# A change to a kernel

A Trainium2 kernel in raw Bass. Each change is traced through the code before it is run; then its result is given, and at the end why.

## The inputs

From the reference program:

~~~python
kernel_name = 'mk_sandwich_d1_jaxref_r8_91a45b'
~~~

The reference program's inputs, by name, type and shape:

~~~text
L0_attn_hidden_states: float32 [4, 512, 512]
L0_attn_q_codes: int32 [512, 4096]
L0_attn_q_scales: float32 [4, 4096]
L0_attn_k_codes: int32 [512, 1024]
L0_attn_k_scales: float32 [4, 1024]
L0_attn_v_codes: int32 [512, 1024]
L0_attn_v_scales: float32 [4, 1024]
L0_attn_o_codes: int32 [4096, 512]
L0_attn_o_scales: float32 [32, 512]
L0_ffn_gate_w: int32 [1376, 512]
L0_ffn_gate_s: float32 [1376]
L0_ffn_up_w: int32 [1376, 512]
L0_ffn_up_s: float32 [1376]
L0_ffn_down_w: int32 [512, 1376]
L0_ffn_down_s: float32 [512]
~~~

## The kernel

This version passes the check below. Parts that the changes do not touch are left out, as marked.

~~~python
import math
from contextlib import ExitStack
import concourse.bass as bass
from concourse import mybir
F32 = mybir.dt.float32
F16 = mybir.dt.float16
I32 = mybir.dt.int32
BF16 = mybir.dt.bfloat16
ALU = mybir.AluOpType
ACT = mybir.ActivationFunctionType
AX = mybir.AxisListType.X
P = 128
NB, S, D = 4, 512, 512
NH, NKV, HD = 32, 8, 128
GS = 128
HG = NH // NKV
KT = D // P
TT = S // P
NT = NB * TT
UNITS = NKV * NB
QW, KW = HG * HD, HD
GW = QW + 2 * KW
DFF = 1376
FT = -(-DFF // P)
FLAST = DFF - (FT - 1) * P
CHUNKS = GW // P
CROWS = NKV * CHUNKS
EXACT = 0
TINY = 1e-30
EPS = 1e-5
X_UP = 16.0
W_UP = 1024.0
P_UP = 4096.0
O_UP = 16.0
H_DOWN = 1.0 / 16.0
QK_UP = 16.0
SCORE_SCALE = float(HD) ** -0.5 / (QK_UP * QK_UP)
MASKED = 2.0 ** 30
NO_MINIMUM = 3.0e38
EXP_UP = math.log(P_UP)
GROUPS = ((3,), (2,), (1, 0))
ORDER = (3, 2, 1, 0)
NG = len(GROUPS)
DONE = (1, 2, 4)
S_AT = {3: (0, 0), 2: (1, 0), 1: (2, 0), 0: (2, 256)}
P_AT = {3: 0, 2: 512, 1: 896, 0: 1152}
PW = 1280
BLOCKS = PW // P
RING = 4
FULL = (("K", "Q0"), ("Q1",), ("Q2", "V"), ("Q3",))
LAST = (("Y0",), ("Y1",), ("Y2", "X0"), ("Y3", "X1"))
START = ("K", "Q0", "Q1", "Q2", "V", "Q3")
ROPED = tuple(piece for piece in START if piece != "V")
def slot_sequence(pieces):
    return pieces[:1] + ("O0", "O1", "O2") + pieces[1:] + ("O3",)
def sequence(slots):
    return tuple(x for pieces in slots for x in slot_sequence(pieces))
ENTRIES = len(sequence(FULL))
def place(slots, h, name):
    return sum(len(slot_sequence(p)) for p in slots[:h]) + slot_sequence(slots[h]).index(name)
def bank_of(U_parity, e):
    return (ENTRIES * U_parity + e) % RING
def pieces_before(U):
    return len(START) * (U + 1)
def outs_before(U):
    return HG * KT * U - 3 * KT
def made(U, r, h, slots):
    return [(U + 1, 1 - r, piece, bank_of(r, place(slots, h, piece)), pieces_before(U) + START.index(piece) + 1)
            for piece in slots[h] if piece[0] in "KVQ"]
def made_before(U, r, h, slots):
    return made(U, r, h - 1, slots) if h else made(U - 1, 1 - r, HG - 1, FULL)
def made_two_before(U, r, h, slots):
    return made(U, r, h - 2, slots) if h > 1 else made(U - 1, 1 - r, HG - 2 + h, FULL)
def rope_index(V, piece):
    return len(ROPED) * V + ROPED.index(piece)
ROPE_BUF = {"K": 0, "Q0": 1, "Q1": 2, "Q2": 0, "Q3": 2}
BUF_USERS = {buf: tuple(piece for piece in ROPED if ROPE_BUF[piece] == buf) for buf in range(3)}
def swaps_landed(V, piece):
    users = BUF_USERS[ROPE_BUF[piece]]
    return 32 * (len(users) * V + users.index(piece) + 1)
def buffer_before(V, piece):
    users = BUF_USERS[ROPE_BUF[piece]]
    at = users.index(piece)
    return rope_index(V, users[at - 1]) + 1 if at else rope_index(V - 1, users[-1]) + 1
def after(eng, sem, value):
    if isinstance(value, int) and value <= 0:
        return
    eng.wait_ge(sem, value)
def flat(ap):
    return ap.rearrange("p a w -> p (a w)")
def layer(nc, x, w_codes, w_scales, o_codes, o_scales,
          gate_t, gate_s, up_t, up_s, down_t, down_s, cos_t, sin_t, ident_in, mask_in,
          head_scales, keep_in, scratch, out):
    ctx = ExitStack()
    with ctx:
        def sem(name):
            return ctx.enter_context(nc.semaphore(name))
        def psum(name, shape):
            return ctx.enter_context(nc.psum_tensor(name, shape, F32))
        def sb(name, shape, dt, where=ctx):
            return where.enter_context(nc.sbuf_tensor(name, shape, dt))
        ps_s = psum("ps_s", [P, 3, 512])
        ps_o = psum("ps_o", [P, 512])
        ps_p = psum("ps_p", [P, RING, 512])
        gu_bank = [ps_s[:, 0, :], ps_s[:, 1, :], ps_s[:, 2, :], ps_o[:, :]]
        row_bank = [ps_p[:, 2, :], ps_p[:, 3, :], ps_o[:, :]]
        turn_bank = [ps_p[:, 2, :], ps_p[:, 3, :]]
        y = sb("y", [P, NB, KT, S], F32)
        x_hi = sb("x_hi", [P, KT, NB * S], F16)
        x_lo = sb("x_lo", [P, KT, NB * S], F16)
        ffn_w = sb("ffn_w", [P, 2 * KT * DFF + FT * D], F16)
        gate_w = ffn_w[:, 0:KT * DFF].rearrange("p (k f) -> p k f", k=KT)
        up_w = ffn_w[:, KT * DFF:2 * KT * DFF].rearrange("p (k f) -> p k f", k=KT)
        down_w = ffn_w[:, 2 * KT * DFF:].rearrange("p (k d) -> p k d", k=FT)
        pts = ffn_w[:, 2 * KT * DFF:2 * KT * DFF + 4 * PW].rearrange("p (b k q) -> p b k q", k=BLOCKS, q=P)
        pt_hi, pt_lo = pts[:, 0:2, :, :], pts[:, 2:4, :, :]
        xs = ffn_w[:, 0:2 * NT * D].bitcast(F32).rearrange("p (t d) -> p t d", d=D)
        gate_f = sb("gate_f", [P, FT], F32)
        up_f = sb("up_f", [P, FT], F32)
        ident = sb("ident", [P, P], F32)
        stats = sb("stats", [P, 4, 6], F32)
        mv = sb("mv", [P, 4, 2], F32)
        ve = sb("ve", [P, 4], F32)
        rstd = sb("rstd", [P, 4], F32)
        minus_half = sb("minus_half", [P, 4], F32)
        swap = sb("swap", [P, 3, S], F32)
        rot = sb("rot", [P, 3, S], F32)
        xres, xn = swap, rot
        att = ctx.enter_context(ExitStack())
        w_hi = sb("w_hi", [P, 2 * KT, GW], F16, att)
        w_lo = sb("w_lo", [P, 2 * KT, GW], F16, att)
        wo = sb("wo", [P, 2 * HG, D], F16, att)
        w_code = sb("w_code", [P, 2, GW], I32, att)
        w_scale = sb("w_scale", [P, 2, GW], F32, att)
        o_code = sb("o_code", [P, D], I32, att)
        wo_scale = sb("wo_scale", [P, NH, KT], F32, att)
        k_hi = sb("k_hi", [P, 2, S], F16, att)
        k_lo = sb("k_lo", [P, 2, S], F16, att)
        v_hi = sb("v_hi", [P, 2, S], F16, att)
        v_lo = sb("v_lo", [P, 2, S], F16, att)
        q_hi = sb("q_hi", [P, HG, S], F16, att)
        q_lo = sb("q_lo", [P, HG, S], F16, att)
        other = sb("other", [P, 3, S], F32, att)
        prob = sb("prob", [P, 2, PW], F32, att)
        p_hi = sb("p_hi", [P, PW], F16, att)
# ... lines 146 to 253 left out
        def rows_of(t):
            return y[:, t // TT, :, (t % TT) * P:(t % TT + 1) * P]
        def w_product(n):
            return prob[:, n % 2, 0:GW] if isinstance(n, int) and n < KT else w_scale[:, n % 2, :]
        block = ctx.enter_context(nc.Block())
        @block.sync
        def _(sp):
            def load_x(b):
                sp.dma_start(xs[:, b * TT:(b + 1) * TT, :],
                             x[b].rearrange("(t p) d -> p t d", p=P)).then_inc(x_in[b], 16)
            def load_code(n, buf):
                G, k = (n >> 2) & (NKV - 1), n & (KT - 1)
                sp.dma_start(w_code[:, buf, :],
                             w_codes[bass.ds(G, 1), bass.ds(k * P, P), :].rearrange("a p w -> p (a w)")
                             ).then_inc(w_in[buf], 16)
            def load_scale(n, buf):
                G, k = (n >> 2) & (NKV - 1), n & (KT - 1)
                sp.dma_start(w_scale[:, buf, :],
                             scratch[bass.ds(k, 1), bass.ds(G, 1), :].rearrange("k a w -> (k a) w").to_broadcast([P, GW])
                             ).then_inc(w_in[buf], 16)
            def load_w(n, buf):
                if n < KT + 2:
                    after(sp, w_prod, n - 1)
                else:
                    sp.wait_ge(w_lod, n - 1)
                sp.sem_inc(sp_passed)
                load_code(n, buf)
                load_scale(n, buf)
            def load_o(m):
                after(sp, o_cent, m)
                sp.sem_inc(sp_passed)
                H = m & (NH - 1)
                sp.dma_start(o_code[:, :], o_codes[bass.ds(H * P, P), :]).then_inc(o_in, 16)
            def swap_halves(V, vpar, piece):
                buf = ROPE_BUF[piece]
                after(sp, rot_sum, buffer_before(V, piece))
                sp.sem_inc(sp_passed)
                sp.wait_ge(other_done, rope_index(V, piece) + 1)
                sp.sem_inc(sp_passed)
                sp.dma_start(swap[0:64, buf, :], other[64:128, buf, :]).then_inc(swap_in[buf], 16)
                sp.dma_start(swap[64:128, buf, :], other[0:64, buf, :]).then_inc(swap_in[buf], 16)
            def turn_p_hi(n, hp):
                after(sp, oq_ps, n - 1)
                sp.sem_inc(sp_passed)
                sp.wait_ge(p_hid, n + 1)
                sp.sem_inc(sp_passed)
                sp.dma_start_transpose(pt_hi[:, hp, :, :], p_hi[:, :]).then_inc(pt_hi_in, 16)
            def turn_p_lo(n, hp):
                sp.wait_ge(p_lod, n + 1)
                sp.sem_inc(sp_passed)
                sp.dma_start_transpose(pt_lo[:, hp, :, :], p_lo[:, :]).then_inc(pt_lo_in, 16)
            def turn_o(n, hp):
                after(sp, o_ps, (n - 1) * KT)
                sp.sem_inc(sp_passed)
                sp.wait_ge(oq_lod, n + 1)
                sp.sem_inc(sp_passed)
                sp.dma_start_transpose(ot[:, hp, :, :], flat(o_parts[:, :, :])).then_inc(ot_in, 16)
# ... lines 311 to 342 left out
            def load_res(t):
                after(sp, m_res, t - 1)
                sp.dma_start(xres[:, t % 2, :], x[t // TT, (t % TT) * P:(t % TT + 1) * P, :]).then_inc(res_in[t % 2], 16)
            def unit(U, r, slots=FULL, first=False, more=True, last=False):
                for h in range(HG):
                    n = U * HG + h
                    if first and h == 0:
                        swap_halves(0, 0, "Q3")
                    else:
                        for V, vpar, piece, bank, taken in made_before(U, r, h, slots):
                            if piece != "V":
                                swap_halves(V, vpar, piece)
                    turn_p_hi(n, h % 2)
                    turn_p_lo(n, h % 2)
                    if not (first and h < 2):
                        turn_o(n - 2, h % 2)
                    if first:
                        load_o(h + 1)
                    elif h == 0 and not last:
                        load_o(U + HG)
                    if h == 3 and more:
                        load_w(U + 6, r)
                    if last:
                        if h == 0:
                            sp.wait_ge(rot_sum, len(ROPED) * UNITS)
                        load_res(h)
# ... lines 369 to 388 left out
        def _(pool):
# ... lines 390 to 392 left out
            def rstd_batch(b):
                pool.wait_ge(ln_ve, b + 1)
                pool.tensor_tensor(rstd[:, :], ve[:, :], minus_half[:, :], ALU.pow).then_inc(ln_rstd, 1)
            def rope_add(V, vpar, piece, taken):
                buf = ROPE_BUF[piece]
                pool.wait_ge(piece_dve, taken)
                pool.sem_inc(pool_passed)
                pool.wait_ge(swap_in[buf], swaps_landed(V, piece))
                pool.sem_inc(pool_passed)
                pool.tensor_tensor(rot[:, buf, :], rot[:, buf, :], swap[:, buf, :], ALU.add).then_inc(rot_sum, 1)
            def rope_low(V, vpar, piece):
                buf = ROPE_BUF[piece]
                hi, lo = (k_hi[:, vpar, :], k_lo[:, vpar, :]) if piece == "K" else \
                    (q_hi[:, int(piece[1]), :], q_lo[:, int(piece[1]), :])
                pool.wait_ge(rot_hi, rope_index(V, piece) + 1)
                pool.sem_inc(pool_passed)
                pool.tensor_tensor(lo, rot[:, buf, :], hi, ALU.subtract).then_inc(rot_lo, 1)
            def p_low(n, hp):
                after(pool, pt_lo_in, 16 * n)
                pool.sem_inc(pool_passed)
                pool.wait_ge(p_hid, n + 1)
                pool.sem_inc(pool_passed)
                pool.tensor_tensor(p_lo[:, :], prob[:, hp, :], p_hi[:, :], ALU.subtract).then_inc(p_lod, 1)
            def o_low(n):
                after(pool, ot_in, 16 * n)
                pool.sem_inc(pool_passed)
                pool.wait_ge(oq_hid, n + 1)
                pool.sem_inc(pool_passed)
                pool.tensor_tensor(o_lo, o_f[:, :], o_hi, ALU.subtract).then_inc(oq_lod, 1)
            def dequant(n, buf):
                pool.wait_ge(w_in[buf], 32 * ((n >> 1) + 1))
                pool.sem_inc(pool_passed)
                centred = w_code[:, buf, :].bitcast(F32)
                pool.tensor_scalar(centred, w_code[:, buf, :], -8.0, W_UP, ALU.add, ALU.mult).then_inc(w_centred, 1)
                pool.wait_ge(w_centred, n - KT)
                pool.sem_inc(pool_passed)
                pool.tensor_tensor(w_product(n), centred, w_scale[:, buf, :], ALU.mult).then_inc(w_prod, 1)
            def start_rope(piece):
                rope_add(0, 0, piece, START.index(piece) + 1)
            for b in range(NB):
                pool.memset(y[:, b, :, :], 0.0).then_inc(y_zero, 1)
# ... lines 434 to 445 left out
            def power(q):
                pool.wait_ge(m_ve, q + 1)
                pool.tensor_tensor(rstd[:, q % 4:q % 4 + 1], ve[:, q % 4:q % 4 + 1], minus_half[:, 0:1],
                                   ALU.pow).then_inc(m_rstd, 1)
            def unit(U, r, slots, last=False, first=False):
                for h in range(HG):
                    n = U * HG + h
                    p_low(n, h % 2)
                    if first and h < 2:
                        if h == 1:
                            rope_low(0, 0, "Q3")
                    else:
                        o_low(n - 2)
                        for V, vpar, piece, bank, taken in made_two_before(U, r, h, slots):
                            if piece != "V":
                                rope_low(V, vpar, piece)
                    if first and h == 0:
                        start_rope("Q3")
                    else:
                        for V, vpar, piece, bank, taken in made_before(U, r, h, slots):
                            if piece != "V":
                                rope_add(V, vpar, piece, taken)
                    if h == 1 and not last:
                        dequant(U + 5, 1 - r)
                    if last and h:
                        power(2 * h - 1)
                    if last:
                        power(2 * h)
# ... lines 474 to 494 left out
        def _(act):
            def w_high(n, up=1.0):
                act.wait_ge(w_prod, n + 1)
                act.activation(flat(w_hi[:, bass.ds(n & (2 * KT - 1), 1), :]), w_product(n), ACT.Copy,
                               scale=up).then_inc(w_hid, 1)
            def o_centre(m):
                act.wait_ge(o_in, 16 * (m + 1))
                act.activation(flat(wo[:, bass.ds(m & (2 * HG - 1), 1), :]), o_code[:, :], ACT.Copy,
                               bias=-8.0).then_inc(o_cent, 1)
            def xt_high(b):
                for t in range(b * TT, (b + 1) * TT):
                    act.wait_ge(xt_ps, t + 1)
                    act.activation(x_hi[:, :, t * P:(t + 1) * P],
                                   row_bank[t % 3].rearrange("p (k c) -> p k c", k=KT),
                                   ACT.Copy, scale=X_UP).then_inc(xt_hi, 1)
            def rope_high(V, vpar, piece):
                buf = ROPE_BUF[piece]
                if piece == "K":
                    dst = k_hi[:, vpar, :]
                    after(act, s_ps, (V - 1) * HG * NG)
                else:
                    dst = q_hi[:, int(piece[1]), :]
                    after(act, s_ps, ((V - 1) * HG + int(piece[1]) + 1) * NG)
                act.wait_ge(rot_sum, rope_index(V, piece) + 1)
                act.activation(dst, rot[:, buf, :], ACT.Copy).then_inc(rot_hi, 1)
            def v_high(V, vpar, bank, taken):
                act.wait_ge(piece_ps, taken)
                after(act, oq_ps, (V - 1) * HG)
                act.activation(v_hi[:, vpar, :], ps_p[:, bank, :], ACT.Copy,
                               scale=O_UP / (X_UP * W_UP)).then_inc(v_hid, 1)
            def exps(n, hp, g):
# ... lines 526 to 535 left out
            def p_high(n, hp):
                after(act, pt_hi_in, 16 * n)
                after(act, p_lod, n)
                act.wait_ge(exp_done, (n + 1) * TT)
                act.activation(p_hi[:, :], prob[:, hp, :], ACT.Copy).then_inc(p_hid, 1)
# ... lines 541 to 550 left out
            def rows_out(t, bank):
                act.wait_ge(y_ps, t + 1)
                act.activation(rows_of(t), bank.rearrange("p (k c) -> p k c", k=KT), ACT.Copy).then_inc(y_read, 1)
            def xn_high(t, bank):
                act.wait_ge(m_xt, t + 1)
                act.activation(x_hi[:, :, t * P:(t + 1) * P], bank.rearrange("p (k c) -> p k c", k=KT),
                               ACT.Copy, scale=X_UP).then_inc(m_xhi, 1)
# ... lines 558 to 568 left out
            o_centre(0)
            v_high(0, 0, START.index("V") % 2, START.index("V") + 1)
            rope_high(0, 0, "Q1")
            xt_high(3)
# ... lines 573 to 577 left out
            def ffn_scales():
                act.wait_ge(sc_in, 32)
                act.mul(gate_f[:, :], gate_f[:, :], 1.0 / X_UP).then_inc(sc_cv, 1)
                act.mul(up_f[:, :], up_f[:, :], H_DOWN / X_UP).then_inc(sc_cv, 1)
            def unit(U, r, slots, last=False, first=False):
                for h in range(HG):
                    n = U * HG + h
                    if first and h:
                        o_centre(h)
                    if not (first and h < 2):
                        o_norm(n - 2, (h - 2) % HG)
                    if h == 3 and not last:
                        after(act, o_ps, outs_before(U) + 4)
                        o_centre(U + HG)
                    if h == 2 and not last:
                        act.wait_ge(piece_ps, pieces_before(U))
                        w_high(U + 5)
                    more = not (last and h == HG - 1)
                    if more:
                        exps(n + 1, (h + 1) % 2, 0)
                        exps(n + 1, (h + 1) % 2, 1)
                        exps(n + 1, (h + 1) % 2, 2)
                        p_high(n + 1, (h + 1) % 2)
                    if first and h == 0:
                        rope_high(0, 0, "Q3")
                    else:
                        for V, vpar, piece, bank, taken in made_before(U, r, h, slots):
                            if piece != "V":
                                rope_high(V, vpar, piece)
                    for V, vpar, piece, bank, taken in made(U, r, h, slots):
                        if piece == "V":
                            v_high(V, vpar, bank, taken)
                    for piece in slots[h]:
                        if piece[0] in "XY":
                            (xn_high if piece[0] == "X" else rows_out)(
                                int(piece[1]), ps_p[:, bank_of(r, place(slots, h, piece)), :])
            unit(0, 0, FULL, first=True)
            unit(1, 1, FULL)
# ... lines 616 to 621 left out
            o_norm(UNITS * HG - 1, HG - 1)
            xn_high(TT - 2, ps_p[:, 0, :])
            xn_high(TT - 1, ps_p[:, 1, :])
            act.wait_ge(sc_in, 48)
            act.mul(down_f[:, :], down_f[:, :], 1.0 / H_DOWN).then_inc(sc_cv, 1)
            act.wait_ge(sc_cv, 4)
            def hidden_high(c, f):
                j = c * FT + f
                rows = P if f < FT - 1 else FLAST
                act.wait_ge(hid_done, j + 1)
                after(act, d_ps, c * TT)
                act.activation(h_hi[0:rows, f, :], hid[0:rows, j % 2, :], ACT.Copy).then_inc(h_hid, 1)
# ... lines 634 to 649 left out
        def _(pe):
            pe.wait_ge(const_in, 16)
            def xt(b):
                for t in range(b * TT, (b + 1) * TT):
                    pe.wait_ge(ln_done, t + 1)
                    after(pe, xt_lo, t - 2)
                    for k in range(KT):
                        mm = pe.transpose(row_bank[t % 3][:, k * P:(k + 1) * P], xs[:, t, k * P:(k + 1) * P], ident[:, :])
                    mm.then_inc(xt_ps, 1)
            def by_half(weights):
                return weights.rearrange("p (g k) w -> p g k w", g=2)
            def project(V, batch, piece, bank):
                a = QW if piece == "K" else int(piece[1]) * HD
                half = (V >> 2) & 1
                x0 = batch * S
                for k in range(KT):
                    if isinstance(V, int) and V == 0:
                        pe.wait_ge(w_hid if k == EXACT else w_lod, k + 1)
                    wh, wl = (flat(by_half(part)[:, bass.ds(half, 1), k, a:a + HD]) for part in (w_hi, w_lo))
                    xh, xl = x_hi[:, k, x0:x0 + S], x_lo[:, k, x0:x0 + S]
                    pe.matmul(ps_p[:, bank, :], wh, xh, start=(k == 0), stop=False)
                    mm = pe.matmul(ps_p[:, bank, :], wh, xl, start=False, stop=False)
                    if k != EXACT:
                        mm = pe.matmul(ps_p[:, bank, :], wl, xh, start=False, stop=(k == KT - 1))
                mm.then_inc(piece_ps, 1)
            def project_v(V, batch, bank):
                half = (V >> 2) & 1
                x0 = batch * S
                a = QW + KW
                for k in range(KT):
                    wh, wl = (flat(by_half(part)[:, bass.ds(half, 1), k, a:a + HD]) for part in (w_hi, w_lo))
                    for i in range(TT):
                        o = ps_p[:, bank, i * HD:(i + 1) * HD]
                        xh, xl = (part[:, k, x0 + i * P:x0 + (i + 1) * P] for part in (x_hi, x_lo))
                        pe.matmul(o, xh, wh, start=(k == 0 and i == 0), stop=False)
                        pe.matmul(o, xh, wl, start=False, stop=False)
                        mm = pe.matmul(o, xl, wh, start=False, stop=(k == KT - 1 and i == TT - 1))
                mm.then_inc(piece_ps, 1)
            def output(U, h, hp, nt, bank):
                w = flat(by_half(wo)[:, bass.ds((U >> 2) & 1, 1), h, nt * P:(nt + 1) * P])
                pe.matmul(ps_p[:, bank, :], w, flat(ot[:, hp, 0:TT, :]), start=True, stop=False)
                pe.matmul(ps_p[:, bank, :], w, flat(ot[:, hp, TT:2 * TT, :]), start=False, stop=True).then_inc(o_ps, 1)
            def scores(n, U, upar, h, g):
                if g == 0:
                    pe.wait_ge(rot_lo, rope_index(U, f"Q{h}") + 1)
                    after(pe, low_done, n * TT)
                for i in GROUPS[g]:
                    bank, col = S_AT[i]
                    w = (i + 1) * P
                    o = ps_s[:, bank, col:col + w]
                    qh, ql = q_hi[:, h, i * P:(i + 1) * P], q_lo[:, h, i * P:(i + 1) * P]
                    pe.matmul(o, qh, k_hi[:, upar, 0:w], start=True, stop=False)
                    pe.matmul(o, qh, k_lo[:, upar, 0:w], start=False, stop=False)
                    mm = pe.matmul(o, ql, k_hi[:, upar, 0:w], start=False, stop=True)
                mm.then_inc(s_ps, 1)
            def attend(n, upar, hp, v_taken):
# ... lines 706 to 709 left out
                for i in ORDER:
                    o = ps_o[:, i * P:(i + 1) * P]
                    for j in range(i + 1):
                        vh, vl = v_hi[:, upar, j * HD:(j + 1) * HD], v_lo[:, upar, j * HD:(j + 1) * HD]
                        ph, pl = (part[:, hp, P_AT[i] // P + j, :] for part in (pt_hi, pt_lo))
                        pe.matmul(o, ph, vh, start=(i == ORDER[0] and j == 0), stop=False)
                        pe.matmul(o, ph, vl, start=False, stop=False)
                        mm = pe.matmul(o, pl, vh, start=False, stop=(i == ORDER[-1]))
                mm.then_inc(oq_ps, 1)
            def turn_y(t, bank):
                for k in range(KT):
                    mm = pe.transpose(bank[:, k * P:(k + 1) * P],
                                      y[:, t // TT, k, (t % TT) * P:(t % TT + 1) * P], ident[:, :])
                mm.then_inc(y_ps, 1)
            def turn_xn(t, bank):
                pe.wait_ge(m_xn, t + 1)
                for k in range(KT):
                    mm = pe.transpose(bank[:, k * P:(k + 1) * P], xn[:, t % 2, k * P:(k + 1) * P], ident[:, :])
                mm.then_inc(m_xt, 1)
            def start_piece(j):
                after(pe, piece_dve, j - 1)
                if j == 0:
                    pe.wait_ge(xt_lo, TT)
                (project_v(0, 0, j % 2) if START[j] == "V" else project(0, 0, START[j], j % 2))
            xt(0)
            start_piece(0)
            start_piece(1)
            xt(1)
            start_piece(2)
            start_piece(3)
            xt(2)
            start_piece(4)
            for g in range(NG):
                scores(0, 0, 0, 0, g)
            xt(3)
            start_piece(5)
            def unit(U, b, slots, last=False, first=False):
                r = b % 2
                names = sequence(slots)
                idle = place(slots, 3, "O0") if first else 0
                def bank_free(e):
                    if first and e < RING + idle:
                        skipped = [x for x, name in enumerate(names[:idle]) if name[0] == "O"]
                        used = [x for x in range(e) if x not in skipped and bank_of(r, x) == bank_of(r, e)]
                        pe.wait_ge(piece_dve, len(START) + sum(q[0] in "KVQ" for q in names[:used[-1] + 1]) if used
                                   else len(START))
                        return
                    back = e - RING
                    ahead = names[back] if back >= 0 else sequence(FULL)[back]
                    if back < 0:
                        tail = sequence(FULL)[back + 1:] if back < -1 else ()
                        outs = outs_before(U) - sum(q[0] == "O" for q in tail)
                        pieces = pieces_before(U) - sum(q[0] in "KVQ" for q in tail)
                    else:
                        outs = outs_before(U) + sum(q[0] == "O" for q in names[:back + 1])
                        pieces = pieces_before(U) + sum(q[0] in "KVQ" for q in names[:back + 1])
                    if ahead[0] == "O":
                        after(pe, o_add, outs)
                    elif ahead[0] == "Y":
                        pe.wait_ge(y_read, int(ahead[1]) + 1)
                    elif ahead[0] == "X":
                        pe.wait_ge(m_xlo, int(ahead[1]) + 1)
                    else:
                        pe.wait_ge(piece_dve, pieces)
                def out_tile(n, h, nt):
                    if first and h < 3:
                        return
                    e = place(slots, h, f"O{nt}")
                    bank_free(e)
                    if nt == 0:
                        pe.wait_ge(ot_in, 16 * (n - 2))
                    if h < 3:
                        output(U - 1, h + 1, (h + 1) % 2, nt, bank_of(r, e))
                    else:
                        if first:
                            pe.wait_ge(o_cent, 1)
                        elif b == 0 and nt == 0:
                            pe.wait_ge(o_cent, U + HG)
                        output(U, 0, 0, nt, bank_of(r, e))
                for h in range(HG):
                    n = U * HG + h
                    more = not (last and h == HG - 1)
                    nxt = (n + 1, U, r, h + 1) if h < HG - 1 else (n + 1, U + 1, (r + 1) % 2, 0)
                    if h > 1:
                        attend(n - 2, r, h % 2, pieces_before(U - 1) + START.index("V") + 1)
                    elif not first:
                        attend(n - 2, 1 - r, h % 2, pieces_before(U - 2) + START.index("V") + 1)
                    if more:
                        for g in range(NG):
                            scores(*nxt, g)
                    for entry in slot_sequence(slots[h]):
                        if entry[0] == "O":
                            out_tile(n, h, int(entry[1]))
                            continue
                        e = place(slots, h, entry)
                        if first and h == 0:
                            pe.wait_ge(xt_lo, NT)
                        bank_free(e)
                        bank = ps_p[:, bank_of(r, e), :]
                        if entry[0] == "Y":
                            turn_y(int(entry[1]), bank)
                        elif entry[0] == "X":
                            turn_xn(int(entry[1]), bank)
                        else:
                            if b == NB - 1 and entry == START[0]:
                                pe.wait_ge(w_lod, U + 5)
                            if entry == "V":
                                project_v(U + 1, (b + 1) % NB, bank_of(r, e))
                            else:
                                project(U + 1, (b + 1) % NB, entry, bank_of(r, e))
            unit(0, 0, FULL, first=True)
            unit(1, 1, FULL)
            for U in range(2, UNITS - 1):
                unit(U, U % NB, FULL)
            unit(UNITS - 1, NB - 1, LAST, last=True)
            outs = outs_before(UNITS) + 3 * KT
            def last_output(h, nt, bank):
                if nt == 0:
                    pe.wait_ge(ot_in, 16 * ((UNITS - 1) * HG + h + 1))
                output(UNITS - 1, h, h % 2, nt, bank)
            attend(UNITS * HG - 2, (UNITS - 1) % 2, 0, 0)
            pe.wait_ge(m_xlo, 2)
            pe.wait_ge(y_read, TT)
            pe.wait_ge(o_add, outs - 3 * KT)
            for nt in range(KT):
                last_output(1, nt, nt)
            attend(UNITS * HG - 1, (UNITS - 1) % 2, 1, 0)
            pe.wait_ge(o_add, outs - 3 * KT + 1)
            turn_xn(TT - 2, ps_p[:, 0, :])
            pe.wait_ge(o_add, outs - 3 * KT + 2)
            turn_xn(TT - 1, ps_p[:, 1, :])
            for nt in range(KT):
                pe.wait_ge(o_add, outs - 2 * KT)
                if nt == 2:
                    pe.wait_ge(m_xlo, TT)
                last_output(2, nt, (nt + 2) % RING)
            for nt in range(KT):
                pe.wait_ge(o_add, outs - 2 * KT + nt + 1)
                last_output(3, nt, (nt + 2) % RING)
            pe.wait_ge(oq_norm, UNITS * HG * TT)
            pe.wait_ge(ffn_in, 2 * KT * 16)
            for c in range(NB):
                for f in range(FT):
                    j = c * FT + f
                    rows = P if f < FT - 1 else FLAST
                    if f == 0:
                        pe.wait_ge(m_xlo, (c + 1) * TT)
                    if c + 1 < NB and f in (0, 2, 4, 6):
                        t = (c + 1) * TT + f // 2
                        pe.wait_ge(y_read, t)
                        if t == TT:
                            pe.wait_ge(o_add, outs)
                        turn_y(t, turn_bank[0])
                    if c + 1 < NB and f in (4, 6, 8, 10):
                        t = (c + 1) * TT + (f - 4) // 2
                        pe.wait_ge(m_xlo, t)
                        turn_xn(t, turn_bank[1])
                    after(pe, silu_done, j - 1)
                    after(pe, hid_done, j - 1)
                    for w, bank, done in ((gate_w, 2 * (j % 2), g_ps), (up_w, 2 * (j % 2) + 1, u_ps)):
                        o = gu_bank[bank][0:rows, :]
                        for k in range(KT):
                            wk = w[:, k, f * P:f * P + rows]
                            pe.matmul(o, wk, x_hi[:, k, c * S:(c + 1) * S], start=(k == 0), stop=False)
                            mm = pe.matmul(o, wk, x_lo[:, k, c * S:(c + 1) * S], start=False, stop=(k == KT - 1))
                        mm.then_inc(done, 1)
                for i in range(TT):
                    t = c * TT + i
                    after(pe, z_done, t - 1)
                    if t == 0:
                        pe.wait_ge(down_in, 32)
                    for f in range(FT):
                        rows = P if f < FT - 1 else FLAST
                        w = down_w[0:rows, f, :]
                        if i == 0:
                            pe.wait_ge(h_lod, c * FT + f + 1)
                        pe.matmul(ps_p[:, t % 2, :], h_hi[0:rows, f, i * P:(i + 1) * P], w, start=(f == 0), stop=False)
                        mm = pe.matmul(ps_p[:, t % 2, :], h_lo[0:rows, f, i * P:(i + 1) * P], w,
                                       start=False, stop=(f == FT - 1))
                    mm.then_inc(d_ps, 1)
        @block.vector
        def _(dve):
            def w_low(n, up=1.0, exact=False):
                dve.wait_ge(w_hid, n + 1)
                at = bass.ds(n & (2 * KT - 1), 1)
                a = QW + KW if exact else 0
                dve.scalar_tensor_tensor(flat(w_lo[:, at, a:GW]), w_product(n)[:, a:GW], up, flat(w_hi[:, at, a:GW]),
                                         ALU.mult, ALU.subtract).then_inc(w_lod, 1)
            def exact_rows():
                dve.wait_ge(rows_in, 32)
                dve.tensor_copy(row_round, scale_rows[:, EXACT, :]).then_inc(row_step, 1)
                dve.tensor_scalar(row_sum, scale_rows[:, EXACT, :], TINY, None, ALU.add).then_inc(row_step, 1)
                dve.wait_ge(row_step, 2)
                dve.reciprocal(row_inv, row_sum).then_inc(row_step, 1)
                dve.wait_ge(row_step, 3)
                dve.scalar_tensor_tensor(row_ratio, row_round, TINY, row_inv, ALU.add, ALU.mult).then_inc(row_step, 1)
                dve.wait_ge(row_step, 4)
                dve.tensor_scalar(row_ratio, row_ratio, 1.0, keep[:, 0:1], ALU.subtract, ALU.mult).then_inc(row_step, 1)
                dve.wait_ge(row_step, 5)
                dve.tensor_scalar(row_ratio, row_ratio, 1.0, None, ALU.add).then_inc(row_step, 1)
# ... lines 910 to 923 left out
            def dequant(n, buf):
                dve.wait_ge(w_in[buf], 32 * ((n >> 1) + 1))
                if isinstance(n, int) and n < KT:
                    after(dve, w_lod, n - 1)
                dve.sem_inc(dve_passed)
                dve.scalar_tensor_tensor(w_product(n), w_code[:, buf, :], -8.0, w_scale[:, buf, :],
                                         ALU.add, ALU.mult).then_inc(w_prod, 1)
            def norm_stats(b):
                for i in range(TT):
                    dve.wait_ge(x_in[b], 16) if b else dve.wait_ge(x0_in[i], 16)
                    dve.bn_stats(stats[:, i, :], xs[:, b * TT + i, :]).then_inc(ln_stat, 1)
                for i in range(TT):
                    dve.wait_ge(ln_stat, 2 * TT * b + TT)
                    dve.bn_aggr(mv[:, i, :], stats[:, i, :]).then_inc(ln_stat, 1)
                dve.wait_ge(ln_stat, 2 * TT * (b + 1))
                dve.tensor_scalar(ve[:, :], mv[:, :, 1], EPS, None, ALU.add).then_inc(ln_ve, 1)
            def norm_rows(b):
                dve.wait_ge(ln_rstd, b + 1)
                for i in range(TT):
                    t = b * TT + i
                    dve.tensor_scalar(xs[:, t, :], xs[:, t, :], mv[:, i, 0:1], rstd[:, i:i + 1],
                                      ALU.subtract, ALU.mult).then_inc(ln_done, 1)
            def xt_low(b):
                for t in range(b * TT, (b + 1) * TT):
                    dve.wait_ge(xt_hi, t + 1)
                    dve.scalar_tensor_tensor(x_lo[:, :, t * P:(t + 1) * P],
                                             row_bank[t % 3].rearrange("p (k c) -> p k c", k=KT), X_UP,
                                             x_hi[:, :, t * P:(t + 1) * P], ALU.mult, ALU.subtract).then_inc(xt_lo, 1)
            def take(V, vpar, piece, bank, taken):
                if piece == "V":
                    dve.wait_ge(v_hid, V + 1)
                    dve.sem_inc(dve_passed)
                    dve.scalar_tensor_tensor(v_lo[:, vpar, :], ps_p[:, bank, :], O_UP / (X_UP * W_UP),
                                             v_hi[:, vpar, :], ALU.mult, ALU.subtract).then_inc(piece_dve, 1)
                else:
                    buf = ROPE_BUF[piece]
                    dve.wait_ge(piece_ps, taken)
                    dve.sem_inc(dve_passed)
                    after(dve, swap_in[buf], swaps_landed(V, piece) - 32)
                    dve.sem_inc(dve_passed)
                    G = (V >> 2) & (NKV - 1)
                    f = factor[:, bass.ds(NH + G if piece == "K" else G * HG + int(piece[1]), 1)]
                    dve.scalar_tensor_tensor(other[:, buf, :], ps_p[:, bank, :], f, sin[:, :],
                                             ALU.mult, ALU.mult).then_inc(other_done, 1)
                    after(dve, rot_lo, buffer_before(V, piece))
                    dve.sem_inc(dve_passed)
                    dve.scalar_tensor_tensor(rot[:, buf, :], ps_p[:, bank, :], f, cos[:, :],
                                             ALU.mult, ALU.mult).then_inc(piece_dve, 1)
            def start_piece(j):
                if j == 0:
                    dve.wait_ge(table_in, 64)
                take(0, 0, START[j], j % 2, j + 1)
            def add_output(U, b, h, nt, bank, n):
                dve.wait_ge(o_ps, n + 1)
                tile = y[:, b, nt, :]
                scale = wo_scale[:, bass.ds(((U >> 2) & (NKV - 1)) * HG + h, 1), nt]
                dve.scalar_tensor_tensor(tile, ps_p[:, bank, :], scale, tile, ALU.mult, ALU.add).then_inc(o_add, 1)
            def lows(n, hp, g):
                if g == 0:
                    after(dve, p_lod, n - 1)
                    dve.sem_inc(dve_passed)
                dve.wait_ge(s_ps, n * NG + g + 1)
                dve.sem_inc(dve_passed)
                for i in GROUPS[g]:
                    bank, col = S_AT[i]
                    w = (i + 1) * P
                    dve.tensor_tensor_reduce(prob[:, hp, P_AT[i]:P_AT[i] + w], ps_s[:, bank, col:col + w],
                                             mask[:, S - w:], -SCORE_SCALE, NO_MINIMUM, ALU.add, ALU.min,
                                             accum_out=low[:, hp, i:i + 1]).then_inc(low_done, 1)
            def invert(n, h):
                dve.wait_ge(exp_done, (n + 1) * TT)
                dve.reciprocal(inv_sum[:, h, :], exp_sum[:, h % 2, :]).then_inc(inv_done, 1)
            exact_rows()
            norm_stats(0)
            dequant(0, 0)
            norm_rows(0)
            dequant(1, 1)
            w_low(0, W_UP, exact=True)
            xt_low(0)
            dequant(2, 0)
            w_low(1, W_UP)
            dequant(3, 1)
            w_low(2, W_UP)
            w_low(3, W_UP)
            norm_stats(1)
            exact_factors()
            norm_rows(1)
            start_piece(0)
            start_piece(1)
            xt_low(1)
            norm_stats(2)
            start_piece(2)
            norm_rows(2)
            start_piece(3)
            xt_low(2)
            norm_stats(3)
            start_piece(4)
            norm_rows(3)
            dequant(4, 0)
            xt_low(3)
            w_low(4, W_UP, exact=True)
            dve.wait_ge(mask_set, 1)
            for g in range(NG):
                lows(0, 0, g)
            start_piece(5)
            dve.wait_ge(y_zero, NB)
            dve.wait_ge(sc_cv, 1)
            step, asked = [0], [0]
            def link(ins):
                step[0] += 1
                ins.then_inc(m_step, 1)
                dve.wait_ge(m_step, step[0])
            def statistics(source):
                q = asked[0] % 4
                asked[0] += 1
                link(dve.bn_stats(stats[:, q, :], source))
                link(dve.bn_aggr(mv[:, q, :], stats[:, q, :]))
                dve.tensor_scalar(ve[:, q:q + 1], mv[:, q, 1:2], EPS, None, ALU.add).then_inc(m_ve, 1)
            def newest():
                dve.wait_ge(m_rstd, asked[0])
                return (asked[0] - 1) % 4
            def rows_first(t):
                dve.wait_ge(y_read, t + 1)
                statistics(rows_of(t))
            def rows_add(t):
                q = newest()
                link(dve.tensor_scalar(rows_of(t), rows_of(t), mv[:, q, 0:1], rstd[:, q:q + 1],
                                       ALU.subtract, ALU.mult))
                dve.wait_ge(res_in[t % 2], 16 * (t // 2 + 1))
                dve.tensor_tensor(rows_of(t), rows_of(t), xres[:, t % 2, :].rearrange("p (k c) -> p k c", k=KT),
                                  ALU.add).then_inc(m_res, 1)
                dve.wait_ge(m_res, t + 1)
                statistics(rows_of(t))
            def to_xn(t):
                q = newest()
                if t == 0:
                    dve.wait_ge(rot_lo, len(ROPED) * UNITS)
                after(dve, m_xt, t - 1)
                dve.tensor_scalar(xn[:, t % 2, :].rearrange("p (k c) -> p k c", k=KT), rows_of(t), mv[:, q, 0:1],
                                  rstd[:, q:q + 1], ALU.subtract, ALU.mult).then_inc(m_xn, 1)
            def xn_low(t, bank):
                dve.wait_ge(m_xhi, t + 1)
                dve.scalar_tensor_tensor(x_lo[:, :, t * P:(t + 1) * P], bank.rearrange("p (k c) -> p k c", k=KT), X_UP,
                                         x_hi[:, :, t * P:(t + 1) * P], ALU.mult, ALU.subtract).then_inc(m_xlo, 1)
            def add_last(h, nt, bank):
                add_output(UNITS - 1, NB - 1, h, nt, bank, outs_before(UNITS) + (h - 1) * KT + nt)
            def unit(U, b, slots, last=False, first=False):
                r = b % 2
                def out_tile(h, nt):
                    bank = bank_of(r, place(slots, h, f"O{nt}"))
                    before = outs_before(U) + h * KT + nt
                    if h > 2:
                        add_output(U, b, 0, nt, bank, before)
                    elif not first:
                        add_output(U - 1, (b - 1) % NB, h + 1, nt, bank, before)
                for h in range(HG):
                    n = U * HG + h
                    hp = (h + 1) % 2
                    more = not (last and h == HG - 1)
                    if more:
                        for g in range(NG):
                            lows(n + 1, hp, g)
                    invert(n, h)
                    if last and h:
                        rows_add(h - 1)
                    taken_now = {item[2]: item for item in made(U, r, h, slots)}
                    for entry in slot_sequence(slots[h]):
                        if entry[0] == "O":
                            out_tile(h, int(entry[1]))
                        elif entry[0] == "X":
                            xn_low(int(entry[1]), ps_p[:, bank_of(r, place(slots, h, entry)), :])
                        elif entry in taken_now and entry != "V":
                            take(*taken_now[entry])
                    if "V" in taken_now:
                        take(*taken_now["V"])
                    if h == 3 and not last:
                        w_low(U + 5, exact=(b + 5) % KT == EXACT)
                    if last and h:
                        to_xn(h - 1)
                    if last:
                        rows_first(h)
            unit(0, 0, FULL, first=True)
            unit(1, 1, FULL)
            for U in range(2, UNITS - 1):
                unit(U, U % NB, FULL)
            unit(UNITS - 1, NB - 1, LAST, last=True)
            def hidden_low(c, f):
                j = c * FT + f
                rows = P if f < FT - 1 else FLAST
                dve.wait_ge(h_hid, j + 1)
                dve.tensor_tensor(h_lo[0:rows, f, :], hid[0:rows, j % 2, :], h_hi[0:rows, f, :],
                                  ALU.subtract).then_inc(h_lod, 1)
            rows_add(TT - 1)
            for nt in range(KT):
                add_last(1, nt, nt)
            to_xn(TT - 1)
            xn_low(TT - 2, ps_p[:, 0, :])
            xn_low(TT - 1, ps_p[:, 1, :])
            for h in (2, 3):
                for nt in range(KT):
                    add_last(h, nt, (nt + 2) % RING)
            dve.wait_ge(sc_cv, 4)
            def finish(t):
                i = t % TT
                q = newest()
                link(dve.tensor_scalar(z[:, i, :], z[:, i, :], mv[:, q, 0:1], rstd[:, q:q + 1],
                                       ALU.subtract, ALU.mult))
                zi = z[:, i, :].rearrange("p (k c) -> p k c", k=KT)
                dve.tensor_tensor(zi, zi, rows_of(t), ALU.add).then_inc(out_rdy, 1)
            for c in range(NB):
                for f in range(FT):
                    j = c * FT + f
                    rows = P if f < FT - 1 else FLAST
                    if c + 1 < NB and f in (4, 6, 8, 10):
                        xn_low((c + 1) * TT + (f - 4) // 2, turn_bank[1])
                    dve.wait_ge(silu_done, j + 1)
                    dve.wait_ge(u_ps, j + 1)
                    after(dve, h_lod, j - 1)
                    dve.scalar_tensor_tensor(hid[0:rows, j % 2, :], gu_bank[2 * (j % 2) + 1][0:rows, :],
                                             up_f[0:rows, f:f + 1], silu[0:rows, j % 2, :],
                                             ALU.mult, ALU.mult).then_inc(hid_done, 1)
                    if f:
                        hidden_low(c, f - 1)
                    if c + 1 < NB:
                        t = (c + 1) * TT + f // 2
                        if f in (2, 4, 6, 8):
                            to_xn(t - 1)
                        if f in (0, 2, 4, 6):
                            rows_first(t)
                        if f in (1, 3, 5, 7):
                            rows_add(t)
                hidden_low(c, FT - 1)
                for i in range(TT):
                    t = c * TT + i
                    dve.wait_ge(d_ps, t + 1)
                    after(dve, out_dma[i], 16 * c)
                    dve.tensor_tensor(z[:, i, :], ps_p[:, t % 2, :], down_f[:, :], ALU.mult).then_inc(z_done, 1)
                    dve.wait_ge(z_done, t + 1)
                    statistics(z[:, i, :])
                    finish(t)
def rope_tables():
    import numpy as np
    f32 = np.float32
    inv = f32(1.0) / f32(10000.0) ** (np.arange(0, HD, 2, dtype=f32) / f32(HD))
    angle = np.arange(S, dtype=f32)[:, None] * inv[None, :]
    up = f32(QK_UP / (X_UP * W_UP))
    cos, sin = np.cos(angle).T * up, np.sin(angle).T * up
    return np.concatenate([cos, cos]).astype(f32), np.concatenate([sin, -sin]).astype(f32)
def halves(a):
    import numpy as np
    r, c = a.shape
    return np.ascontiguousarray(a.reshape(r, c // HD, HD // 2, 2).transpose(0, 1, 3, 2).reshape(r, c))
def by_group(*arrays):
    import numpy as np
    return np.concatenate([a.reshape(a.shape[0], NKV, -1).transpose(1, 0, 2) for a in arrays], axis=2)
def by_head(a):
    return a.reshape(-1, HD).T
def by_partition(scales):
    import numpy as np
    return np.pad(scales, (0, FT * P - DFF)).reshape(FT, P).T
def kernel(**inputs):
    import numpy as np
    import concourse.bacc as bacc
    from concourse.bass_utils import run_bass_kernel_spmd
    given = {k.replace("L0_", "").replace("attn_", "").replace("ffn_", ""): np.asarray(v) for k, v in inputs.items()}
    cos, sin = rope_tables()
    arrays = {
# ... lines 1191 to 1201 left out
        "keep_in": np.tile((np.arange(CHUNKS) < (QW + KW) // P).astype(np.float32), NKV)[:, None],
# ... lines 1203 to 1205 left out
    args = [nc.dram_tensor(k, v.shape, mybir.dt.from_np(v.dtype), kind="ExternalInput").ap() for k, v in arrays.items()]
    out = nc.dram_tensor("out", (NB, S, D), F32, kind="ExternalOutput").ap()
    scratch = nc.dram_tensor("scratch", (KT, NKV, GW), F32, kind="Internal").ap()
    layer(nc, *args, scratch, out)
    return run_bass_kernel_spmd(nc, [arrays], core_ids=[0]).results[0]["out"]
~~~

## The check

Each version is built for the chip and then run in the instruction-level simulator with its race detector on. The run must end, and the outputs must be finite and agree with the reference within bounds. A version can fail by a data race, a semaphore race, a deadlock, NaN or inf, wrong values, a read of memory that it has not written, or a refusal by the build. The simulator fills memory that was never written with NaN and refuses most reads of bytes that still belong to an earlier tile.

## Change 1, to the kernel above

~~~diff
--- before.py
+++ after.py
@@ -52,7 +52,7 @@
 START = ("K", "Q0", "Q1", "Q2", "V", "Q3")
 ROPED = tuple(piece for piece in START if piece != "V")
 def slot_sequence(pieces):
-    return pieces[:1] + ("O0", "O1", "O2") + pieces[1:] + ("O3",)
+    return pieces + ("O0", "O1", "O2", "O3")
 def sequence(slots):
     return tuple(x for pieces in slots for x in slot_sequence(pieces))
 ENTRIES = len(sequence(FULL))
~~~

### Trace

1. The diff has one hunk. `slot_sequence(pieces)` changes from first piece, O0, O1, O2, remaining pieces, O3 to all pieces followed by O0..O3. This moves the results of `place` and `sequence`, and through `bank_of` the `ps_p` bank (ring of 4) of each entry that moves. It also moves the waits computed in `bank_free` (on `piece_dve`, `o_add`, `y_read`, `m_xlo`) and the entry order on PE and DVE. No shape or semaphore is added.

2. Entries of FULL, in the new order:
   - slot 0: K=0, Q0=1, O0..O3=2..5
   - slot 1: Q1=6, O0..O3=7..10
   - slot 2: Q2=11, V=12, O0..O3=13..16
   - slot 3: Q3=17, O0..O3=18..21

   `ENTRIES` stays 22, so odd parity adds 22 mod 4 = 2 to the bank number. The piece order K, Q0, Q1, Q2, V, Q3 still equals `START`, so the `taken` numbers in `made` still match PE's `piece_ps` increments.

3. Does the first unit keep its banks apart? `idle = place(slots, 3, "O0")` is now 18, so every e below 22 takes the special branch.
   - K, Q0, Q1 and Q2 (banks 0, 1, 2, 3) find no earlier used entry and wait for `piece_dve` 6.
   - V (bank 0) has used=[0] and waits for 7.
   - Q3 (bank 1) has used=[1] and waits for 8.
   - O0 (e=18, bank 2) waits for Q1: 9. O1 (bank 3) waits for Q2: 10.
   - O2 (bank 0) has last user 12 and waits for 11. O3 (bank 1) has last user 17 and waits for 12.

   In U=0 outs of h<3 return early on PE, and DVE's `elif not first` skips the same ones. V is taken at the end of slot 2 with nothing between. All these counts can be met, and each is the count of the bank's last reader.

4. Can K and Q0 back to back in DVE starve on the rope buffers? For V=1, K waits for `rot_lo` at `rope_index(0,"Q2")+1` = 4, and Q0 waits for `rope_index(0,"Q0")+1` = 2. Those values come from unit 0 pieces, which do not wait on slot 0 outs of unit 1. No cycle arises there.

5. Unit 1, slots 0 and 1, on PE. `outs_before(1)` = 4 and `pieces_before(1)` = 12.
   - e=0: back=-4 names O0 of the previous slot 3; the tail holds three outs, so `o_add` 1 is needed.
   - e=4: back=0 is K, needing `piece_dve` 13. e=5: back=1 is Q0, needing 14.
   - e=10: back=6 is Q1, needing 15.

   DVE takes K, Q0 and Q1 in entry order ahead of that slot's outs, so each is reached.

6. Unit 1, slot 2. PE runs Q2 (e=11), V (e=12), O0, O1, O2, O3. O2 at e=15 has back=11, Q2, needing `piece_dve` 16; DVE takes Q2 before any out of this slot. O3 at e=16 has back=12, `names[12]` = "V". The names up to it hold five pieces, so PE waits for `piece_dve` >= 12+5 = 17.

7. Who supplies the 17th increment? In DVE's loop the branch `elif entry in taken_now and entry != "V"` skips V, and `take(*taken_now["V"])` comes only after the loop over the whole slot. The loop's last entry is O3. `out_tile(2, 3)` has before = 4 + 2*4 + 3 = 15, so `add_output` does `dve.wait_ge(o_ps, 16)`.

8. Can `o_ps` reach 16 by another path? It is incremented only in `output`, once per tile. Unit 0 gave 4, slots 0 and 1 of unit 1 gave 8, and O0..O2 of slot 2 gave 3: total 15. The 16th belongs to O3, behind PE's wait for `piece_dve` 17. DVE stands at `piece_dve` 16 and sits before the V take. Could ACT or Pool break it? `v_high` increments only `v_hid`, and Pool only waits on `piece_dve`. Both queues are fixed programs, so the cycle holds on every schedule.

9. Was this closed before the change? In the old order slot 2 is Q2, O0, O1, O2, V, O3. O3's ring predecessor was then Q2, and V's bank was next needed in slot 3, after DVE's late take. The late take was safe only with V near the slot's end.

10. Remaining places. LAST slot 2 becomes Y2, X0, O0..O3, and DVE handles X in entry order, while Y is read by ACT. It lies beyond the stall. `attend`'s first lines, `o_norm` and `exps` are partly left out; none of them can supply the missing `piece_dve` increment.

11. Weighing: unit 0 and the first two slots of unit 1 show no bank reuse without its wait. The first failure is a certain cycle at unit 1, slot 2: PE waits for V's `piece_dve`, and DVE waits for O3's `o_ps`. The forecast is a deadlock.

Verdict before the run: it deadlocks (chance of passing: 2 in 100).

### Result

The version deadlocked.

~~~text
DeadlockException: Deadlock detected!
simulate(): machine quiescent with 10 timeline(s) still parked — deadlock:
  Core 0: PE waits for DVE, DVE waits for PE.
  Core 0: PE is stuck at I-11218 (Matmult, kernel.py:690): piece_dve (Sem149) is 16 and must be >= 17. DVE I-23698 (TensorScalarPtr, kernel.py:956) would add 1, but comes 2 instructions after I-23695, where DVE is stuck; 175 more instructions would add to it.
  Core 0: DVE is stuck at I-23695 (TensorScalarPtr, kernel.py:980): o_ps (Sem172) is 15 and must be >= 16. PE I-11219 (Matmult, kernel.py:691) would add 1, but comes 1 instruction after I-11218, where PE is stuck; 496 more instructions would add to it.
  Core 0: ACT is stuck at I-6158 (EventSemaphore, just before kernel.py:546): oq_ps (Sem167) is 5 and must be >= 6. PE I-11253 (Matmult, kernel.py:717) would add 1, but comes 33 instructions after I-11218, where PE is stuck; 122 more instructions would add to it.
  Core 0: SP is stuck at I-273 (EventSemaphore, just before kernel.py:300): oq_ps (Sem167) is 5 and must be >= 6. PE I-11253 (Matmult, kernel.py:717) would add 1, but comes 33 instructions after I-11218, where PE is stuck; 122 more instructions would add to it.
  Core 0: PL is stuck at I-3198 (EventSemaphore, just before kernel.py:421): oq_hid (Sem169) is 5 and must be >= 6. ACT I-6165 (Activation, kernel.py:550) would add 1, but comes 6 
~~~

## Trying a fix

Steps 6 to 8 found this fault. PE's Matmult waits for `piece_dve` 17 (it is 16) before O3; DVE's `add_output` waits for `o_ps` 16 (it is 15), two instructions ahead of the V take. ACT, SP and Pool wait downstream. The repair must take V in entry order.

~~~diff
--- before.py
+++ after.py
@@ -1093,8 +1093,6 @@
                         elif entry[0] == "X":
                             xn_low(int(entry[1]), ps_p[:, bank_of(r, place(slots, h, entry)), :])
-                        elif entry in taken_now and entry != "V":
+                        elif entry in taken_now:
                             take(*taken_now[entry])
-                    if "V" in taken_now:
-                        take(*taken_now["V"])
                     if h == 3 and not last:
                         w_low(U + 5, exact=(b + 5) % KT == EXACT)
~~~

DVE now takes V before the outs of slot 2, so `piece_dve` reaches 17 without O3. The take needs `v_hid`; ACT's `v_high` needs PE's V projection and work from before those outs, so no new cycle shows. The order of `piece_dve` increments is unchanged. In LAST, X0 and X1 are already handled in entry order and their predecessors are met. The left-out lines of `attend` and `exps` are the remaining risk. Chance of passing: 90 in 100.

The patched version passed the check.

The pass confirms that the late V take was the fault. Entry order was one way to mend it, not a must: DVE only has to take V before it waits for slot 2's O3. The patch cures it and keeps the whole new slot order, in LAST too, though the patched version was not run on a chip. It gives up one overlap: in slot 2 DVE no longer adds O0 to O3 while ACT's `v_high` is pending, as the take now waits for `v_hid` first. No other printed piece is taken out of entry order.

## Why change 1 failed

The rule comes from the kernel's own code: `bank_free` makes the matmul of entry e wait for the reader of entry e - 4, so where DVE is that reader, it must release entry e - 4 before it waits for entry e itself. DVE's late V take stands in the passing kernel too. It was protected there because O3's predecessor was entry 12, O0, while V was entry 15 and its bank was next used by entry 19, in slot 3.

A chip would hang: the semaphores cannot be met in any timing, and the Trainium skill's page on debugging hangs lists unsatisfiable waits as a cause of hangs (not run on hardware).

The trace in hindsight. The forecast of a deadlock was right, by the real cause. Steps 6 to 8 decided it, and their numbers hold.

Step 9 is false in "O3's ring predecessor was then Q2". In the old order Q2 is 11, O0 12, O1 13, O2 14, V 15, O3 16, so O3's predecessor is O0; Q2 is V's predecessor. The finding does not rest on it.

Step 3 is also false in its last clause, "each is the count of the bank's last reader", for three entries. Before K, bank 0 was last read by the start's V, at `piece_dve` 5, so 6 is more than that count. Before Q1 and Q2, banks 2 and 3 held transposes of x, whose last reads PE awaits through `pe.wait_ge(xt_lo, NT)` in slot 0. These banks are still free when they are written.

The waits of step 3 (6, 6, 6, 6, 7, 8, 9, 10, 11, 12) and step 5 (1, 13, 14, 15) recount correctly. The first run settles that unit 0 and the earlier slots of unit 1 do not stall. It never reached LAST, which step 10 left open; the patched version ran through LAST in the new order and passed.

To carry over. When entries of a bank ring are reordered, recompute each entry's predecessor and check that the consumer releases that bank before it waits for the new entry, especially where one consumer handles a piece out of the listed order.
